# Cross-attention, shared feed-forward network and top-4 routed experts with capacity

A Trainium2 kernel in raw Bass, and a series of changes to it. Each change is traced through the code, then its result is given.

A token phase walks 128 tiles of 128 tokens through a software pipeline: at step n each engine handles the tile or the group of four tiles whose lag constant (`SCORES`, `MIX`, `X2`, `FFN_UP`, `TABLE` and so on) matches. PE does the matmuls, ACT and DVE the hi/lo splits and elementwise work, Pool some of the low-part subtractions and the scatters into `slot_table`, and SP the loads, stores and DMA transposes. An expert phase then loads the table into `idx_near` and `idx_far`, gathers rows of `x2aug`, runs the 32 experts and adds the weighted rows into `out`. Its buffers reuse the SBUF of the token phase. Every cross-engine order is a hand-written semaphore count.

## The inputs

The reference program's inputs, by name, type and shape:

~~~text
x: float32 [16, 1024, 512]
ctx_768: float32 [16, 64, 384]
L0_xattn_Wq: float32 [512, 512]
L0_xattn_Wk: float32 [384, 512]
L0_xattn_Wv: float32 [384, 512]
L0_xattn_Wo: float32 [512, 512]
L0_xattn_bo: float32 [512]
L0_ffn_gate_w: bfloat16 [32, 512]
L0_ffn_bias: float32 [32]
L0_ffn_W1: bfloat16 [32, 512, 256]
L0_ffn_W3: bfloat16 [32, 512, 256]
L0_ffn_W2: bfloat16 [32, 256, 512]
L0_ffn_sw1: bfloat16 [256, 512]
L0_ffn_sw3: bfloat16 [256, 512]
L0_ffn_sw2: bfloat16 [512, 256]
~~~

## The kernel

This version passes the check below. Parts that the changes do not touch are left out, as marked.

~~~python
import math
from contextlib import ExitStack
import concourse.bass as bass
from concourse import mybir
F32 = mybir.dt.float32
F32R = mybir.dt.float32r
F16 = mybir.dt.float16
BF16 = mybir.dt.bfloat16
I32 = mybir.dt.int32
U32 = mybir.dt.uint32
ALU = mybir.AluOpType
ACT = mybir.ActivationFunctionType
AX = mybir.AxisListType
P = 128
B, S, D = 16, 1024, 512
SKV, DC = 64, 384
H, DH = 8, 64
KD, KC = D // P, DC // P
PAIRS = H // 2
E, TOP, CAP, I = 32, 4, 512, 256
TOKENS = B * S
TILES = TOKENS // P
GROUPS = TILES // 4
TPB = S // P
SLOTS = E * CAP
KI = I // P
ROW = D + E
PAD = CAP
LINE = 16
EPS = 1e-5
SKIP = float(1 << 20)
TOPSLOT = float(1 << 22)
ABSENT, TAKEN = -3.0e38, 3.0e38
LN2 = math.log(2.0)
GUESS_SCALE, GUESS_BIAS = -0.5 * LN2 / 2.0 ** 23, 0.5 * LN2 * (127.0 - 0.0435)
CENTRE = 1.0 + 1.7e-4
EXPONENT = 0x7F800000
P_SCALE, M_TOP = 2.0 ** 12, 2.0 ** 14
XRING = 5
PAIRB = B // 2
X_LOAD, LN1_SUM, LN1_SQUARE, ROOTS, XT_LOAD, XT_SPLIT, SCORES, MIX, X1 = 2, 3, 4, 6, 6, 7, 8, 9, 10
X2, LOGITS, FFN_UP, FFN_DOWN = 13, 14, 17, 19
ROUTE, MEMBERS, SLOTS_AT, WEIGHTS, OUT, W_STORE, TABLE = 17, 18, 19, 20, 20, 21, 20
STEPS = TILES - 4 + TABLE + 4
NEWTON = 7
LAST = GROUPS - 1
DVE_LOWS = GROUPS - 2
LATER = 3
def at(n, lag):
    t = n - lag
    return t if 0 <= t < TILES else None
def group_at(n, lag):
    g = (n - lag) // 4
    return g if (n - lag) % 4 == 0 and 0 <= g < GROUPS else None
def pair_at(n, lag):
    q = (n - lag) // 2
    return q if (n - lag) % 2 == 0 and 0 <= q < TILES // 2 else None
def roots_at(n):
    k = (n - ROOTS) // 2
    return k if (n - ROOTS) % 2 == 0 and 0 <= k < TILES // 2 + LATER else None
def chunk_at(n, lag):
    b, j = divmod(n - lag, TPB)
    return (b, j) if 0 <= b < B else (None, None)
def kv_job(n):
    for bp in range(PAIRB):
        for q in range(2):
            if n == max(16 * bp - 1, 0) + 4 * q:
                return bp, q
    return None, None
def bound_job(n):
    for bp in range(PAIRB):
        if n == max(16 * bp - 1, 0) + 4 + (bp > 0):
            return bp
    return None
def kv_jobs_until(n):
    return sum(kv_job(m)[0] is not None for m in range(n + 1))
def after(eng, sem, count):
    if count > 0:
        eng.wait_ge(sem, count)
def build(nc, x, xT, ctxT, wqT, wk, wv, wo, bo, gateT, bias, w1, w3, w2, sw1T, sw3T, sw2T, out):
    x2aug = nc.dram_tensor("x2aug", (TOKENS + PAD, ROW), F32, kind="Internal").ap()
    table = nc.dram_tensor("slot_table", (SLOTS, LINE), I32, kind="Internal").ap()
    tokens_and_experts(nc, x, xT, ctxT, wqT, wk, wv, wo, bo, gateT, bias, w1, w3, w2, sw1T, sw3T, sw2T, out, x2aug, table)
def tokens_and_experts(nc, x, xT, ctxT, wqT, wk, wv, wo, bo, gateT, bias, w1, w3, w2, sw1T, sw3T, sw2T, out, x2aug, table):
    stack = ExitStack()
    with stack:
        ident = stack.enter_context(nc.sbuf_tensor("ident", [P, P], F32))
        memory = ExitStack()
        def sb(name, shape, dt):
            return memory.enter_context(nc.sbuf_tensor(name, shape, dt))
        def pb(name):
            return memory.enter_context(nc.psum_tensor(name, [P, 512], F32))
        def sem(name):
            return stack.enter_context(nc.semaphore(name))
# ... lines 95 to 159 left out
        over = sb("over", [P, 4, E], F32)
        x2t_h = sb("x2t_h", [P, 2, KD, 4 * P], F16)
        x2t_l = sb("x2t_l", [P, 2, KD, 4 * P], F16)
        hid = sb("hid", [P, 4 * P], F32)
        ht_h = sb("ht_h", [P, KI, 4 * P], F32R)
        ht_l = sb("ht_l", [P, KI, 4 * P], F32R)
        far_list = sb("far_list", [P, (E - NEAR) * CHUNKS * LINE], I32)
        tok = sb("tok", [P, TILES], I32)
        tok_line = sb("tok_line", [P, 2, 4, LINE], I32)
        slot = sb("slot", [P, 2, 4, TOP], I32)
        slot_f = sb("slot_f", [P, 4, 8], F32)
        wfull = sb("wfull", [P, 2, 4, E], F32)
        place = taken[:, :, 0:E]
        S_ps, O_ps, BOUND_ps = [pb("S_ps0"), pb("S_ps1")], pb("O_ps"), pb("BOUND_ps")
        PREP_ps, R_ps, G_ps, U_ps = pb("PREP_ps"), pb("R_ps"), pb("G_ps"), pb("U_ps")
        logit_ps = R_ps[:, 0:4 * E].rearrange("p (i e) -> p i e", i=4)
        rank_ps = R_ps[:, 4 * E:8 * E].rearrange("p (i e) -> p i e", i=4)
        kv_ps = PREP_ps[:, :].rearrange("p (q b j) -> p q b j", q=PAIRS, b=2)
        wk_loaded, wv_loaded, wo_loaded, wq_loaded = sem("wk_loaded"), sem("wv_loaded"), sem("wo_loaded"), sem("wq_loaded")
        bo_loaded, ffn_loaded, down_loaded, fill_stored = sem("bo_loaded"), sem("ffn_loaded"), sem("down_loaded"), sem("fill_stored")
        zero_set, fill_set, const_set, ident_set = sem("zero_set"), sem("fill_set"), sem("const_set"), sem("ident_set")
        head_set, mean_set, wq_ready, bo_hi_set, bo_ready = sem("head_set"), sem("mean_set"), sem("wq_ready"), sem("bo_hi_set"), sem("bo_ready")
        down_ready = sem("token_down_ready")
        zrow = xr[:, 8:10, :].rearrange("p a d -> p (a d)")[:, 0:ROW]
        fill = xr[:, 16:20, :].rearrange("p a d -> p (a d)")[:, 0:SLOTS // P * LINE].bitcast(I32)
        down_raw = xr[:, 11, :].bitcast(BF16).rearrange("p (c d) -> p c d", c=KI)
        bo_raw = xr[0:33, 12, :]
# ... lines 187 to 224 left out
        def prep_bank(b, j):
            if b:
                return PREP_ps
            return (PREP_ps, U_ps, G_ps, O_ps, U_ps, G_ps, O_ps, U_ps)[j]
        def x_pair(g, k):
            r = 4 * (g % XRING) + 2 * k
            return xr[:, r:r + 2, :]
        def x_tile(t):
            return xr[:, t % (4 * XRING), :]
# ... lines 234 to 236 left out
        with nc.Block() as block:
            @block.sync
            def _(sp):
                def load_context(bp):
                    for b in range(2):
                        sp.dma_start(ctx_sb[:, :, b, :], ctx_batches[2 * bp + b]).then_inc(ctx_loaded, 16)
# ... lines 243 to 252 left out
                def load_turned(t):
                    after(sp, xt_hi, t - 1)
                    after(sp, xt_lo, t - 1)
                    sp.dma_start(xt[:, t % 2, :, :], xT[t]).then_inc(xt_loaded[t % 2], 16)
                def set_up():
# ... lines 258 to 271 left out
                    sp.dma_start(up_sb[:, :, I:2 * I], sw3T.rearrange("(c p) i -> p c i", p=P)).then_inc(ffn_loaded, 16)
                    sp.dma_start(down_raw, sw2T.rearrange("(c p) d -> p c d", p=P)).then_inc(down_loaded, 16)
                    sp.wait_ge(zero_set, 1)
                    for r in range(TOKENS, TOKENS + PAD, P):
                        sp.dma_start(x2aug[r:r + P, :], zrow).then_inc(fill_stored, 16)
                        sp.dma_start(out[r:r + P, :], zrow[:, 0:D]).then_inc(fill_stored, 16)
                    sp.wait_ge(fill_set, 1)
                    sp.dma_start(table.rearrange("(e p c) l -> p e (c l)", e=E, p=P),
                                 fill.rearrange("p (e c) -> p e c", e=E)).then_inc(fill_stored, 16)
                def step(n):
                    t = at(n, XT_LOAD)
                    if t:
                        load_turned(t)
                    for bp in range(1, PAIRB):
                        if n == 16 * bp - 4:
                            sp.wait_ge(kv_done, bp * 2)
                            load_context(bp)
                    t = at(n, X2)
                    if t is not None:
                        sp.wait_ge(x2_done, t + 1)
                        sp.dma_start(x2_tiles[t][:, 0:D], x2[:, t % 2, :]).then_inc(x2_stored[t % 2], 16)
                        g, i = t // 4, t % 4
                        after(sp, u_done, g * 4 - 6)
                        for n_lo, part, turned in ((x2_hi, x2_h, x2t_h), (x2_lo, x2_l, x2t_l)):
                            sp.wait_ge(n_lo, t + 1)
                            sp.dma_start_transpose(turned[:, g % 2, :, i * P:(i + 1) * P], part[:, :]).then_inc(x2_turned, 16)
                    t = at(n, MIX)
                    if t is not None:
                        after(sp, o_done, t - 1)
                        for split, part, turned in ((p_hi, p_h, pt_h), (p_lo, p_l, pt_l)):
                            sp.wait_ge(split, t + 1)
                            sp.dma_start_transpose(turned[:, t % 2, :, :], part[:, :]).then_inc(p_turned, 16)
                    for k in range(2):
                        g = group_at(n, OUT + k)
                        if g is not None:
                            sp.wait_ge(g_free, g * 4 + 3 + k)
                            sp.wait_ge(u_free, g * 4 + 3 + k)
                            sp.dma_start(out_pairs[2 * g + k], x_pair(g, k)).then_inc(out_stored[g % XRING][k], 16)
                    q = pair_at(n, X_LOAD)
                    if q is not None and q >= 4:
                        load_tokens(q // 2, q % 2)
                    g = group_at(n, W_STORE)
                    if g is not None:
                        sp.wait_ge(w_ready, g + 1)
                        sp.dma_start(w_groups[g][:, :, D:ROW], wfull[:, g % 2]).then_inc(w_stored[g % 2], 16)
                    for e in range(EARLY_SETS):
                        if n == TILES + 8 + 2 * e:
                            sp.wait_ge(prep_done, B * 8)
                            load_weights(sp, e)
                    for e in range(EARLY_SETS, WEIGHT_SETS):
                        if n == TILES + 14 + (e - EARLY_SETS) // 3:
                            sp.wait_ge(scores_done, TILES)
                            sp.wait_ge(o_done, TILES)
                            load_weights(sp, e)
                set_up()
# ... lines 327 to 334 left out
            def _(pe):
# ... lines 336 to 351 left out
                def mix(t):
                    b = t // TPB
                    if t % TPB == 0:
                        pe.wait_ge(prep_hi, b * 8 + 8)
                        pe.wait_ge(prep_lo, b * 8 + 8)
                    pe.wait_ge(p_turned, t * 32 + 32)
                    after(pe, x1_done, t)
                    m = 0
                    for p in range(PAIRS):
                        for left, right in ((pt_h, m_h), (pt_h, m_l), (pt_l, m_h)):
                            last = pe.matmul(O_ps[:, :], left[:, t % 2, p, :], right[:, b % 2, p, :],
                                             start=(m == 0), stop=(m == 3 * PAIRS - 1))
                            m += 1
                    last.then_inc(o_done, 1)
                def logits(t):
                    g, i = t // 4, t % 4
# ... lines 368 to 397 left out
                def rank(g):
                    if g == 0:
                        pe.wait_ge(const_set, 9)
                    pe.wait_ge(member_done, g + 1)
                    after(pe, counted, 2 * g)
# ... lines 403 to 423 left out
                def prep_chunk(b, j):
# ... lines 425 to 427 left out
                    after(pe, prep_lo, evicted)
                    pe.wait_ge(kv_read, kv_jobs_until(b * 8 + j + 1) if b or j != KD - 1 else 1)
                    if j < KD:
                        if b == 0 and j == 0:
# ... lines 432 to 445 left out
                def bound_sum(bp):
                    if bp == 0:
                        pe.wait_ge(const_set, 9)
                    pe.wait_ge(bound_set, bp + 1)
                    after(pe, scale_step, bp * 5)
                    pe.matmul(BOUND_ps[:, 0:1], ones_f[:, :], bound[:, :], start=True, stop=True).then_inc(bound_done, 1)
                def step(n):
                    t = at(n, SCORES)
                    if t is not None:
                        scores(t)
                    t = at(n, X1)
                    if t is not None:
                        mix(t)
                    t = at(n, LOGITS)
                    if t is not None:
                        logits(t)
                    bp, q = kv_job(n)
                    if bp is not None:
                        kv(n, bp, q)
                    bp = bound_job(n - 1)
                    if bp is not None:
                        bound_sum(bp)
                    for c in range(2):
                        g = group_at(n, FFN_UP + c)
                        if g is not None:
                            after(pe, g_free, g * 4 + c)
                            up_half(G_ps, 0, g, c).then_inc(g_done, 1)
                            after(pe, u_free, g * 4 + c)
                            up_half(U_ps, I, g, c).then_inc(u_done, 1)
                    for j in range(2):
                        g = group_at(n, FFN_DOWN + j)
                        if g is not None:
                            if g == 0 and j == 0:
                                pe.wait_ge(down_ready, 1)
                            pe.wait_ge(ht_hi, g * 2 + 2)
                            pe.wait_ge(ht_lo, g * 2 + 2)
                            pe.wait_ge(g_free, g * 4 + 2 + j)
                            down_tile(G_ps, 2 * j).then_inc(g_done, 1)
                            pe.wait_ge(u_free, g * 4 + 2 + j)
                            down_tile(U_ps, 2 * j + 1).then_inc(u_done, 1)
                    b, j = chunk_at(n, 1)
                    if b is not None:
                        prep_chunk(b, j)
                    g = group_at(n, MEMBERS)
                    if g is not None:
                        rank(g)
# ... lines 492 to 502 left out
            def _(act):
# ... lines 504 to 539 left out
                def step(n):
# ... lines 541 to 577 left out
                    if m is not None:
                        if m == 0:
                            act.wait_ge(const_set, 9)
                        act.wait_ge(root, m * NEWTON + 1)
                        act.activation(rs[:, m % 2].rearrange("p w i -> p (w i)"), nt[:, 0, :].bitcast(I32), ACT.Exp,
                                       bias=guess_bias[:, :], scale=GUESS_SCALE).then_inc(guessed, 1)
                    t = at(n, MIX)
                    if t is not None:
                        act.wait_ge(prob_done, t + 1)
                        after(act, p_turned, t * 32)
                        act.activation(p_h[:, :], prob[:, t % 2, :, :].rearrange("p h j -> p (h j)"), ACT.Copy,
                                       scale=P_SCALE).then_inc(p_hi, 1)
                    t = at(n, SCORES)
                    if t is not None:
# ... lines 592 to 605 left out
                    if bp is not None:
                        if bp == 0:
                            act.wait_ge(zero_set, 3)
                        act.wait_ge(kv_done, bp * 2 + q + 1)
                        after(act, prep_done, bp * 16 - (4 if q == 0 else 0))
# ... lines 611 to 634 left out
                act.wait_ge(kv_done, PAIRB * 2)
                act.wait_ge(o_done, TILES)
                act.wait_ge(xt_lo, TILES)
                for r in range(2):
                    act.wait_ge(x2_stored[r], TILES // 2 * 16)
                    act.wait_ge(w_stored[r], GROUPS // 2 * 16)
                for r in range(XRING):
                    for k in range(2):
                        act.wait_ge(out_stored[r][k], len(range(r, GROUPS, XRING)) * 16)
                act.wait_ge(ident_set, 2)
                experts_scalar(act)
            @block.gpsimd
            def _(pool):
                def file(t, first, end):
                    if t is None:
                        return
                    g, i = t // 4, t % 4
                    if g == LAST:
                        return
                    if i == 0 and first == 0:
                        if g == 0:
                            pool.wait_ge(fill_stored, (2 * PAD // P + 1) * 16)
                            pool.wait_ge(const_set, 11)
                        pool.wait_ge(slots_ready, 2 * g + 2)
                        pool.sem_inc(passed, 1)
                    for q in range(first, end):
                        pool.indirect_dma_start(
                            table, bass.IndirectOffsetOnAxis(ap=slot[:, g % 2, i, q:q + 1], axis=0),
                            tok_line[:, g % 2, i, :], None, bounds_check=SLOTS - 1, oob_is_err=False).then_inc(scattered[g % 2], 16)
                def step(n):
                    t = at(n, XT_SPLIT)
                    if t is not None:
                        pool.wait_ge(xt_hi, t + 1)
                        after(pool, scores_done, t - 1)
                        pool.tensor_tensor(xt_l[:, t % 2, :, :], xt[:, t % 2, :, :], xt_h[:, t % 2, :, :].bitcast(F32),
                                           ALU.subtract).then_inc(xt_lo, 1)
                    for c in range(2):
                        g = group_at(n, FFN_UP + c + 1)
                        if g is not None and g < DVE_LOWS:
                            pool.wait_ge(ht_hi, g * 2 + c + 1)
                            after(pool, g_done, g * 4)
                            after(pool, u_done, g * 4)
                            pool.tensor_tensor(ht_l[:, c, :], hid[:, :], ht_h[:, c, :].bitcast(F32),
                                               ALU.subtract).then_inc(ht_lo, 1)
                    file(at(n, TABLE), 0, 2)
                    file(at(n, TABLE), 2, TOP)
                    t = at(n, SCORES)
                    if t is not None:
                        pool.wait_ge(rsum_done, t + 1)
                        pool.tensor_tensor(prob[:, t % 2, :, :], prob[:, t % 2, :, :],
                                           rsum[:, :].unsqueeze(2).to_broadcast([P, H, SKV]), ALU.mult).then_inc(prob_done, 1)
                pool.memset(zrow, 0.0).then_inc(zero_set, 1)
                pool.memset(kbd[:, :, :, :], 0.0).then_inc(zero_set, 1)
                pool.memset(vbd[:, :, :, :], 0.0).then_inc(zero_set, 1)
                pool.memset(ident[:, :], 0.0).then_inc(ident_set, 1)
                pool.wait_ge(ident_set, 1)
                pool.affine_select(out=ident[:, :], in_=ident[:, :], compare_op=ALU.not_equal, fill=1.0,
                                   base=0, pattern=[[-1, P]], channel_multiplier=1).then_inc(ident_set, 1)
                pool.iota(fill.rearrange("p (e c l) -> p e c l", e=E, l=LINE), [[0, E], [1, CAP // P], [0, LINE]], base=TOKENS,
                          channel_multiplier=CAP // P).then_inc(fill_set, 1)
                pool.memset(earlier[:, :], 0.0).then_inc(const_set, 1)
                pool.wait_ge(const_set, 1)
                pool.affine_select(out=earlier[:, :], in_=earlier[:, :], compare_op=ALU.is_ge, fill=1.0,
                                   base=0, pattern=[[-1, P]], channel_multiplier=1).then_inc(const_set, 1)
                pool.memset(ones[:, :], 1.0).then_inc(const_set, 1)
                pool.memset(first_slot[:, :], -TOPSLOT).then_inc(const_set, 1)
                pool.wait_ge(const_set, 4)
                pool.iota(first_slot[0:1, :], [[CAP, E]], base=0, channel_multiplier=0,
                          allow_small_or_imprecise_dtypes=True).then_inc(const_set, 1)
                pool.memset(before[:, :], 0.0).then_inc(const_set, 1)
                pool.memset(guess_bias[:, :], GUESS_BIAS).then_inc(const_set, 1)
                pool.memset(ones_f[:, :], 1.0).then_inc(const_set, 1)
                pool.memset(bo_max[:, :], 0.0).then_inc(const_set, 1)
                pool.iota(end_slot[:, :], [[CAP, E]], base=int(CAP - TOPSLOT), channel_multiplier=0,
                          allow_small_or_imprecise_dtypes=True).then_inc(const_set, 1)
                pool.iota(tok[:, :], [[P, TILES]], base=0, channel_multiplier=1).then_inc(const_set, 1)
                for n in range(STEPS):
                    step(n)
                def file_last(q):
                    if q == 0:
                        pool.wait_ge(slots_ready, 2 * LAST + 2)
                        pool.sem_inc(passed, 1)
                    for i in range(4):
                        pool.indirect_dma_start(
                            table, bass.IndirectOffsetOnAxis(ap=slot[:, LAST % 2, i, q:q + 1], axis=0),
                            tok_line[:, LAST % 2, i, :], None, bounds_check=SLOTS - 1, oob_is_err=False).then_inc(filed[q], 16)
                    if q == 1:
                        pool.wait_ge(o_done, TILES)
                        for r in range(2):
                            pool.wait_ge(x2_stored[r], TILES // 2 * 16)
# ... lines 725 to 728 left out
            def _(dve):
# ... lines 730 to 761 left out
                def v_bound(bp):
                    if bp == 0:
                        dve.wait_ge(const_set, 9)
                        dve.wait_ge(wo_loaded, 16)
                        dve.tensor_reduce(wo_max[:, :], wo_sb[:, :, :].rearrange("p q d -> p (q d)"), AX.X, ALU.max,
# ... lines 767 to 793 left out
                def gate(g, c):
                    dve.wait_ge(th_done, g * 2 + c + 1)
                    dve.scalar_tensor_tensor(hid[:, :], hid[:, :], 1.0, G_ps[:, :], ALU.add, ALU.mult).then_inc(g_free, 1)
                def hidden(g, c):
                    dve.wait_ge(u_done, g * 4 + c + 1)
                    dve.wait_ge(g_free, g * 4 + c + 1)
                    dve.tensor_tensor(hid[:, :], hid[:, :], U_ps[:, :], ALU.mult).then_inc(u_free, 1)
                def hidden_lo(g, c):
                    dve.wait_ge(ht_hi, g * 2 + c + 1)
                    after(dve, g_done, g * 4)
                    after(dve, u_done, g * 4)
                    dve.tensor_tensor(ht_l[:, c, :], hid[:, :], ht_h[:, c, :].bitcast(F32), ALU.subtract).then_inc(ht_lo, 1)
                def residual(g, j, bank, done, free):
                    o = x_tile(g * 4 + 2 * j + (1 if bank is U_ps else 0))
                    dve.wait_ge(done, g * 4 + 3 + j)
                    dve.scalar_tensor_tensor(o, bank[:, :], 0.5, o, ALU.mult, ALU.add).then_inc(free, 1)
                def route_sigmoid(g):
                    dve.wait_ge(lexp_plus, g + 1)
                    after(dve, weigh, g * 4)
                    dve.reciprocal(score[:, :, :], lexp[:, :, :]).then_inc(score_done, 1)
                def route_bias(g):
# ... lines 815 to 818 left out
                    dve.tensor_tensor(biased[:, :, 0:E], score[:, :, :],
                                      bias_sb[:, :].unsqueeze(1).to_broadcast([P, 4, E]), ALU.add).then_inc(biased_done, 1)
                def route_best(g):
                    dve.wait_ge(biased_done, g + 1)
# ... lines 823 to 826 left out
                def route_cut(g):
                    dve.wait_ge(best_done, g * 4 + 4)
                    dve.memset(best[:, :, TOP:8], ABSENT).then_inc(cut_done, 1)
                def route_mark(g):
                    dve.wait_ge(cut_done, g + 1)
# ... lines 832 to 835 left out
                def route_count(g):
                    if g:
                        dve.tensor_reduce(gsum[:, :], member[:, :, :].rearrange("p i e -> p e i"), AX.X,
                                          ALU.add).then_inc(counted, 1)
                def route_before(g):
                    if g:
                        dve.wait_ge(counted, g * 2 - 1)
                        dve.wait_ge(rank_done, g)
                        dve.tensor_tensor(before[:, :], before[:, :], gsum[:, :], ALU.add).then_inc(counted, 1)
# ... lines 845 to 866 left out
                def slot_over(g):
                    if g == 0:
                        dve.wait_ge(const_set, 11)
                    dve.wait_ge(rank_done, g + 1)
                    after(dve, spread, g * 4)
                    dve.tensor_tensor(over[:, :, :], rank_ps, end_slot[:, :].unsqueeze(1).to_broadcast([P, 4, E]),
                                      ALU.is_ge).then_inc(over_done, 1)
                def slot_rank(g):
                    dve.wait_ge(over_done, g + 1)
                    dve.scalar_tensor_tensor(place[:, :, :], over[:, :, :], -SKIP, rank_ps, ALU.mult,
                                             ALU.subtract).then_inc(rank_read, 1)
                def slot_place(g):
                    dve.wait_ge(rank_read, g + 1)
                    dve.tensor_tensor(over[:, :, :], place[:, :, :], member[:, :, :], ALU.mult).then_inc(placed, 1)
                def slot_spread(g):
                    dve.wait_ge(placed, g + 1)
                    after(dve, slots_ready, 2 * g)
                    dve.sem_inc(passed, 1)
                    for i in range(4):
                        dve.max(slot_f[:, i, :], over[:, i, :]).then_inc(spread, 1)
                def slot_list(g):
                    dve.wait_ge(spread, g * 4 + 4)
                    after(dve, scattered[g % 2], (g // 2) * 256)
                    dve.tensor_copy(tok_line[:, g % 2], tok[:, 4 * g:4 * g + 4].unsqueeze(2).to_broadcast([P, 4, LINE])).then_inc(slots_ready, 1)
                    dve.tensor_scalar(slot[:, g % 2, :, :], slot_f[:, :, 0:TOP], -1.0, TOPSLOT, ALU.mult,
                                      ALU.add).then_inc(slots_ready, 1)
                def step(n):
                    s8, s9, s10, s13 = at(n, SCORES), at(n, MIX), at(n, X1), at(n, X2)
                    early, members = group_at(n, ROUTE), group_at(n, MEMBERS)
                    slots, weights = group_at(n, SLOTS_AT), group_at(n, WEIGHTS)
# ... lines 897 to 946 left out
                    if s9 is not None:
                        dve.wait_ge(p_hi, s9 + 1)
                        after(dve, p_turned, s9 * 32)
                        dve.scalar_tensor_tensor(p_l[:, :], prob[:, s9 % 2, :, :].rearrange("p h j -> p (h j)"), P_SCALE,
                                                 p_h[:, :], ALU.mult, ALU.subtract).then_inc(p_lo, 1)
                    roots(n, 4)
                    if weights is not None:
# ... lines 954 to 958 left out
                    if s10 is not None:
                        dve.wait_ge(o_done, s10 + 1)
                        c = s10 // (2 * TPB)
                        dve.wait_ge(scale_step, c * 5 + 5)
# ... lines 963 to 999 left out
                        slot_over(members)
                        slot_rank(members)
                dve.memset(mv[:, :, :, :, :], 1.0).then_inc(mv_set, 1)
                dve.memset(head0[:, :].bitcast(F32), 0.0)
                dve.memset(bo_parts[:, :].bitcast(F32), 0.0).then_inc(head_set, 1)
                dve.memset(biased[:, :, :], ABSENT)
                dve.wait_ge(head_set, 1)
                dve.wait_ge(mv_set, 1)
                dve.memset(head0[0:1, 0:DH].bitcast(F32), 1.0)
                dve.memset(head0[32:33, 0:DH].bitcast(F32), 1.0).then_inc(head_set, 1)
                dve.wait_ge(wq_loaded, 16)
                dve.tensor_reduce(mean_q, wqc[:, :, :], AX.X, ALU.add).then_inc(mean_set, 1)
                dve.wait_ge(mean_set, 1)
# ... lines 1013 to 1017 left out
                for n in range(STEPS):
                    if n == 3:
                        dve.wait_ge(const_set, 9)
                        dve.wait_ge(bo_loaded, 32)
                        dve.tensor_reduce(bo_max[0:1, :], bo_raw[0:1, :], AX.X, ALU.max,
# ... lines 1023 to 1028 left out
                dve.wait_ge(u_done, GROUPS * 4)
                dve.wait_ge(o_done, TILES)
                dve.wait_ge(xt_lo, TILES)
                for r in range(2):
# ... lines 1033 to 1036 left out
                        dve.wait_ge(out_stored[r][k], len(range(r, GROUPS, XRING)) * 16)
                experts_vector(dve)
CHUNKS = CAP // P
RING = 6
TURNED = 2
WEIGHT_SETS, EARLY_SETS = 10, 4
NEAR = 12
GATHER, TURN, UP, DOWN, SCATTER = 0, 1, 2, 3, 5
def expert_steps(step):
    for n in range(E + SCATTER):
        step(lambda lag, n=n: n - lag if 0 <= n - lag < E else None)
def experts(nc, stack, ident, w1, w3, w2, out, x2aug, table):
    def sb(name, shape, dt):
        return stack.enter_context(nc.sbuf_tensor(name, shape, dt))
    def pb(name):
        return stack.enter_context(nc.psum_tensor(name, [P, 512], F32))
    def sem(name):
        return stack.enter_context(nc.semaphore(f"experts_{name}"))
    up_w = sb("up_w", [P, 4, KD, 2 * I], BF16)
    down_raw = sb("down_raw", [P, 4, KI, D], BF16)
    ident_r = sb("ident_r", [P, P], F32R)
    down_w = sb("down_w", [P, 2, KI, D], F32R)
    idx_near = sb("idx_near", [P, NEAR, CHUNKS, LINE], I32)
    weights_rest = sb("weights_rest", [P, 3072 - 128 - 2048 - NEAR * CHUNKS * LINE], F32)
    up_more = sb("up_more", [P, WEIGHT_SETS - EARLY_SETS, KD, 2 * I], BF16)
    down_more = sb("down_more", [P, WEIGHT_SETS - EARLY_SETS, KI, D], BF16)
    rows = sb("rows", [P, RING, CHUNKS, ROW], F32R)
    xe_h = sb("xe_h", [P, TURNED, KD, CAP], F16)
    xe_l = sb("xe_l", [P, TURNED, KD, CAP], F16)
    the = sb("the", [P, 2, CAP], F32)
    gte = sb("gte", [P, 2, CAP], F32)
    hie = sb("hie", [P, 2, CAP], F32)
    he_h = sb("he_h", [P, 2, KI, CAP], F32R)
    he_l = sb("he_l", [P, 2, KI, CAP], F32R)
    ye = sb("ye", [P, 4, CHUNKS, D], F32)
    idx_far = sb("idx_far", [P, E - NEAR, CHUNKS, LINE], I32)
    TE_ps = [pb(f"TE_ps{n}") for n in range(2)]
    GE_ps = [pb(f"GE_ps{n}") for n in range(KI)]
    UE_ps = [pb(f"UE_ps{n}") for n in range(KI)]
    YE_ps = [pb(f"YE_ps{n}") for n in range(2)]
    idx_loaded, idx_rest = [sem(f"idx_loaded{q}") for q in range(TOP)], sem("idx_rest")
    set_loaded = [sem(f"set_loaded{n}") for n in range(WEIGHT_SETS)]
    gathered = [sem(f"gathered{n}") for n in range(RING)]
    first_rows = [sem(f"first_rows{n}") for n in range(CHUNKS)]
    added = sem("added")
    passed = sem("passed")
    ident_ready = sem("ident_ready")
    t_done, t_hi, t_lo = sem("t_done"), sem("t_hi"), sem("t_lo")
    ge_done, ue_done, y_done = sem("ge_done"), sem("ue_done"), sem("y_done")
    down_ready, the_done, he_hi = sem("down_ready"), sem("the_done"), sem("he_hi")
    gte_done, hie_done, he_lo, y_read = sem("gte_done"), sem("hie_done"), sem("he_lo"), sem("y_read")
    up_src = [w.rearrange("e (c p) i -> e p c i", p=P) for w in (w1, w3)]
    down_src = w2.rearrange("e (c p) d -> e p c d", p=P)
    table_src = table.rearrange("(e p c) l -> p e c l", e=E, p=P)
    def index(e, c):
        return idx_near[:, e, c, 0:1] if e < NEAR else idx_far[:, e - NEAR, c, 0:1]
    def up_set(e):
        r = e % WEIGHT_SETS
        return up_w[:, r] if r < EARLY_SETS else up_more[:, r - EARLY_SETS]
    def down_set(e):
        r = e % WEIGHT_SETS
        return down_raw[:, r] if r < EARLY_SETS else down_more[:, r - EARLY_SETS]
    def load_weights(sp, e):
        r = e % WEIGHT_SETS
        if e >= WEIGHT_SETS:
            sp.wait_ge(ue_done, 2 * (e - WEIGHT_SETS) + 2)
        for n in range(2):
            sp.dma_start(up_set(e)[:, :, n * I:(n + 1) * I], up_src[n][e]).then_inc(set_loaded[r], 16)
        if e >= WEIGHT_SETS:
            sp.wait_ge(down_ready, e - WEIGHT_SETS + 1)
        sp.dma_start(down_set(e), down_src[e]).then_inc(set_loaded[r], 16)
    def experts_sync(sp, filed):
        for q in range(TOP):
            sp.wait_ge(filed[q], 64)
            to = q + 1 if q < TOP - 1 else NEAR
            sp.dma_start(idx_near[:, q:to, :, :], table_src[:, q:to, :, :]).then_inc(idx_loaded[q], 16)
        sp.dma_start(idx_far[:, :, :, :], table_src[:, NEAR:E, :, :]).then_inc(idx_rest, 16)
        for e in range(WEIGHT_SETS, E):
            load_weights(sp, e)
    def experts_gpsimd(pool, file_last, out_stored):
        def gather(e):
            r = e % RING
            if e < TOP:
                pool.wait_ge(idx_loaded[e], 16)
                pool.sem_inc(passed, 1)
            if e == NEAR:
                pool.wait_ge(idx_rest, 16)
                pool.sem_inc(passed, 1)
            if e == RING - 1:
                for landed_rows, count in out_stored:
                    pool.wait_ge(landed_rows, count)
                pool.sem_inc(passed, 1)
            if e >= RING:
                pool.wait_ge(y_read, (e - RING + 1) * CHUNKS)
                pool.sem_inc(passed, 1)
            for c in range(CHUNKS):
                landed = gathered[r] if e else first_rows[c]
                pool.indirect_dma_start(
                    rows[:, r, c, :].bitcast(F32), None, x2aug,
                    bass.IndirectOffsetOnAxis(ap=index(e, c), axis=0),
                    bounds_check=TOKENS + PAD - 1, oob_is_err=False).then_inc(landed, 16)
        def scatter(e):
            if e:
                pool.wait_ge(added, e * 64)
                pool.sem_inc(passed, 1)
            for c in range(CHUNKS):
                pool.wait_ge(y_read, e * CHUNKS + c + 1)
                pool.sem_inc(passed, 1)
                pool.indirect_dma_start(
                    out, bass.IndirectOffsetOnAxis(ap=index(e, c), axis=0),
                    ye[:, e % 4, c, :], None, bounds_check=TOKENS + PAD - 1, oob_is_err=True,
                    compute_op=ALU.add).then_inc(added, 16)
        def step(at):
            e = at(SCATTER)
            if e is not None:
                scatter(e)
            e = at(GATHER)
            if e is not None:
                gather(e)
                if e + 2 < TOP:
                    file_last(e + 2)
        file_last(0)
        file_last(1)
        expert_steps(step)
        pool.wait_ge(added, E * 64)
    def experts_tensor(pe):
# ... lines 1163 to 1170 left out
        def up(e, c):
            if c == 0:
                pe.wait_ge(set_loaded[e % WEIGHT_SETS], (e // WEIGHT_SETS) * 48 + 48)
                pe.wait_ge(t_hi, e * CHUNKS + CHUNKS)
                pe.wait_ge(t_lo, e * CHUNKS + CHUNKS)
            if e:
                pe.wait_ge(gte_done, (e - 1) * 2 + c + 1)
# ... lines 1178 to 1181 left out
        def turn(e, i):
# ... lines 1183 to 1186 left out
            if e * CHUNKS + i >= 2:
                pe.wait_ge(t_hi, e * CHUNKS + i - 1)
                pe.wait_ge(t_lo, e * CHUNKS + i - 1)
            for kc in range(KD):
                last = pe.transpose(TE_ps[i % 2][:, kc * P:(kc + 1) * P].bitcast(F32R),
                                    rows[:, e % RING, i, kc * P:(kc + 1) * P], ident_r[:, :])
            last.then_inc(t_done, 1)
        def down(e, i):
# ... lines 1195 to 1198 left out
            if e * CHUNKS + i >= 2:
                pe.wait_ge(y_read, e * CHUNKS + i - 1)
            n = 0
            for c in range(KI):
# ... lines 1203 to 1206 left out
            last.then_inc(y_done, 1)
        def step(at):
            t, u, d = at(TURN), at(UP), at(DOWN)
            if u is not None:
                up(u, 0)
            if d is not None:
                down(d, 0)
            if t is not None:
                turn(t, 0)
            if d is not None:
                down(d, 1)
            if t is not None:
                turn(t, 1)
                turn(t, 2)
            if u is not None:
                up(u, 1)
            if t is not None:
                turn(t, 3)
            if d is not None:
                down(d, 2)
                down(d, 3)
        pe.wait_ge(ident_ready, 1)
        expert_steps(step)
    def experts_scalar(act):
        def tanh(e, c):
            act.wait_ge(ge_done, e * 2 + c + 1)
            if e:
                act.wait_ge(gte_done, (e - 1) * 2 + c + 1)
            act.activation(the[:, c, :], GE_ps[c][:, :], ACT.Tanh, scale=0.5).then_inc(the_done, 1)
        def widen_down(e):
            act.wait_ge(set_loaded[e % WEIGHT_SETS], (e // WEIGHT_SETS) * 48 + 48)
            if e >= 2:
                act.wait_ge(y_done, (e - 2) * CHUNKS + CHUNKS)
            act.activation(down_w[:, e % 2, :, :], down_set(e), ACT.Copy).then_inc(down_ready, 1)
        def hidden_hi(e, c):
            act.wait_ge(hie_done, e * 2 + c + 1)
            if e >= 2:
                act.wait_ge(y_done, (e - 2) * CHUNKS + CHUNKS)
            act.activation(he_h[:, e % 2, c, :], hie[:, c, :], ACT.Copy).then_inc(he_hi, 1)
        def turned_hi(e, i):
            act.wait_ge(t_done, e * CHUNKS + i + 1)
            if e >= TURNED:
                act.wait_ge(ue_done, (e - TURNED) * 2 + 2)
            act.activation(xe_h[:, e % TURNED, :, i * P:(i + 1) * P],
                           TE_ps[i % 2][:, :].rearrange("p (c t) -> p c t", c=KD), ACT.Copy).then_inc(t_hi, 1)
        def step(at):
            t, u = at(TURN), at(UP)
            if u is not None:
                tanh(u, 0)
                hidden_hi(u, 0)
            if t is not None:
                turned_hi(t, 0)
                turned_hi(t, 1)
                turned_hi(t, 2)
            if u is not None:
                tanh(u, 1)
                widen_down(u)
            if t is not None:
                turned_hi(t, 3)
            if u is not None:
                hidden_hi(u, 1)
        act.activation(ident_r[:, :], ident[:, :], ACT.Copy).then_inc(ident_ready, 1)
        expert_steps(step)
    def experts_vector(dve):
# ... lines 1271 to 1282 left out
        def hidden_lo(e, c):
            dve.wait_ge(he_hi, e * 2 + c + 1)
            dve.tensor_tensor(he_l[:, e % 2, c, :], hie[:, c, :], he_h[:, e % 2, c, :].bitcast(F32),
                              ALU.subtract).then_inc(he_lo, 1)
        def turned_lo(e, i):
            dve.wait_ge(t_hi, e * CHUNKS + i + 1)
            dst = (slice(None), e % TURNED, slice(None), slice(i * P, (i + 1) * P))
            dve.tensor_tensor(xe_l[dst], TE_ps[i % 2][:, :].rearrange("p (c t) -> p c t", c=KD), xe_h[dst],
                              ALU.subtract).then_inc(t_lo, 1)
        def weighted(e, i):
            if i == 0 and e >= 4:
                dve.wait_ge(added, (e - 3) * 64)
            dve.wait_ge(y_done, e * CHUNKS + i + 1)
            w = rows[:, e % RING, i, :].bitcast(F32)[:, D + e:D + e + 1]
            dve.tensor_scalar(ye[:, e % 4, i, :], YE_ps[i % 2][:, :], w, None, ALU.mult).then_inc(y_read, 1)
        def step(at):
            t, u, d = at(TURN), at(UP), at(DOWN)
            if u is not None:
                gate(u, 0)
                hidden(u, 0)
            if d is not None:
                weighted(d, 0)
            if u is not None:
                hidden_lo(u, 0)
            if t is not None:
                turned_lo(t, 0)
            if d is not None:
                weighted(d, 1)
            if t is not None:
                turned_lo(t, 1)
                turned_lo(t, 2)
            if u is not None:
                gate(u, 1)
                hidden(u, 1)
            if t is not None:
                turned_lo(t, 3)
            if d is not None:
                weighted(d, 2)
            if u is not None:
                hidden_lo(u, 1)
            if d is not None:
                weighted(d, 3)
        expert_steps(step)
    return load_weights, experts_sync, experts_gpsimd, experts_tensor, experts_scalar, experts_vector
def kernel(**inputs):
# ... lines 1328 to 1330 left out
    def plain(name):
        return np.asarray(inputs[name])
# ... lines 1333 to 1353 left out
    args = [nc.dram_tensor(n, a.shape, mybir.dt.from_np(a.dtype), kind="ExternalInput").ap() for n, a in arrays.items()]
    out = nc.dram_tensor("out", (TOKENS + PAD, D), F32, kind="ExternalOutput").ap()
# ... lines 1356 to 1359 left out
~~~

## The check

Each version is built for the chip and then run in the instruction-level simulator with its race detector on. The run must end, and the outputs must be finite and agree with the reference within bounds. A version can fail by a data race (a PSUM bank conflict among them), a semaphore race, a deadlock, NaN or inf, wrong values, a read of memory that it has not written, or a refusal by the build. The simulator fills memory that was never written with NaN and refuses most reads of bytes that still belong to an earlier tile.

## Change 1, to the kernel above

~~~diff
--- before.py
+++ after.py
@@ -177,7 +177,7 @@
         kv_ps = PREP_ps[:, :].rearrange("p (q b j) -> p q b j", q=PAIRS, b=2)
         wk_loaded, wv_loaded, wo_loaded, wq_loaded = sem("wk_loaded"), sem("wv_loaded"), sem("wo_loaded"), sem("wq_loaded")
         bo_loaded, ffn_loaded, down_loaded, fill_stored = sem("bo_loaded"), sem("ffn_loaded"), sem("down_loaded"), sem("fill_stored")
-        zero_set, fill_set, const_set, ident_set = sem("zero_set"), sem("fill_set"), sem("const_set"), sem("ident_set")
+        zero_set, line_set, const_set, ident_set = sem("zero_set"), sem("line_set"), sem("const_set"), sem("ident_set")
         head_set, mean_set, wq_ready, bo_hi_set, bo_ready = sem("head_set"), sem("mean_set"), sem("wq_ready"), sem("bo_hi_set"), sem("bo_ready")
         down_ready = sem("token_down_ready")
         zrow = xr[:, 8:10, :].rearrange("p a d -> p (a d)")[:, 0:ROW]
@@ -275,7 +275,7 @@
                     for r in range(TOKENS, TOKENS + PAD, P):
                         sp.dma_start(x2aug[r:r + P, :], zrow).then_inc(fill_stored, 16)
                         sp.dma_start(out[r:r + P, :], zrow[:, 0:D]).then_inc(fill_stored, 16)
-                    sp.wait_ge(fill_set, 1)
+                    sp.wait_ge(zero_set, 4)
                     sp.dma_start(table.rearrange("(e p c) l -> p e (c l)", e=E, p=P),
                                  fill.rearrange("p (e c) -> p e c", e=E)).then_inc(fill_stored, 16)
                 def step(n):
@@ -286,6 +286,12 @@
                         if n == 16 * bp - 4:
                             sp.wait_ge(kv_done, bp * 2)
                             load_context(bp)
+                    t = at(n, MIX)
+                    if t is not None:
+                        after(sp, o_done, t - 1)
+                        for split, part, turned in ((p_hi, p_h, pt_h), (p_lo, p_l, pt_l)):
+                            sp.wait_ge(split, t + 1)
+                            sp.dma_start_transpose(turned[:, t % 2, :, :], part[:, :]).then_inc(p_turned, 16)
                     t = at(n, X2)
                     if t is not None:
                         sp.wait_ge(x2_done, t + 1)
@@ -295,12 +301,6 @@
                         for n_lo, part, turned in ((x2_hi, x2_h, x2t_h), (x2_lo, x2_l, x2t_l)):
                             sp.wait_ge(n_lo, t + 1)
                             sp.dma_start_transpose(turned[:, g % 2, :, i * P:(i + 1) * P], part[:, :]).then_inc(x2_turned, 16)
-                    t = at(n, MIX)
-                    if t is not None:
-                        after(sp, o_done, t - 1)
-                        for split, part, turned in ((p_hi, p_h, pt_h), (p_lo, p_l, pt_l)):
-                            sp.wait_ge(split, t + 1)
-                            sp.dma_start_transpose(turned[:, t % 2, :, :], part[:, :]).then_inc(p_turned, 16)
                     for k in range(2):
                         g = group_at(n, OUT + k)
                         if g is not None:
@@ -691,7 +691,7 @@
                 pool.affine_select(out=ident[:, :], in_=ident[:, :], compare_op=ALU.not_equal, fill=1.0,
                                    base=0, pattern=[[-1, P]], channel_multiplier=1).then_inc(ident_set, 1)
                 pool.iota(fill.rearrange("p (e c l) -> p e c l", e=E, l=LINE), [[0, E], [1, CAP // P], [0, LINE]], base=TOKENS,
-                          channel_multiplier=CAP // P).then_inc(fill_set, 1)
+                          channel_multiplier=CAP // P).then_inc(zero_set, 1)
                 pool.memset(earlier[:, :], 0.0).then_inc(const_set, 1)
                 pool.wait_ge(const_set, 1)
                 pool.affine_select(out=earlier[:, :], in_=earlier[:, :], compare_op=ALU.is_ge, fill=1.0,
~~~

The iota of `fill` now counts on `zero_set` in place of `fill_set`, and SP issues the `p_h`/`p_l` transposes before the `x2` store and transposes of a step. Two things are to be checked: whether `p_hi` and `p_lo` can reach their counts without the `x2_stored` and `x2_turned` increments now issued after them, and whether each `zero_set` count still stands for the writes its waiter needs.

In step n SP's `MIX` block takes tile n−9 and its `X2` block tile n−13. The `p_h` writer waits on `act.wait_ge(prob_done, t + 1)` and `after(act, p_turned, t * 32)`; the `p_l` writer waits on `p_hi` and the same `p_turned` count. Pool raises `prob_done` for that tile at lag `SCORES` = 8, step n−1, and `t * 32` needs two transposes per tile only up to tile n−10, which SP issued in step n−1. PE first calls `logits` on tile n−13 at step n+1, behind `mix` on tile n−9, which is the order in which SP now issues them. A rewrite of `x2`, `x2_h` or `x2_l` for tile n−13 needs the increments of tiles up to n−14, which SP issued in earlier steps. So `p_hi` and `p_lo` reach their counts first.

Pool raises `zero_set` after the memsets of `zrow`, `kbd` and `vbd`, then after the iota. The Trainium skill's GPSIMD page has each core finish its share of one instruction before the next, and completion needs all eight cores, so count k covers the first k writes. SP's 1 covers `zrow`, ACT's 3 covers `kbd` and `vbd`, and SP's 4 covers `fill`.

Verdict: it passes the check.

Result: the version passed the check.

## Change 2, on top of change 1

~~~diff
--- before.py
+++ after.py
@@ -286,12 +286,6 @@
                         if n == 16 * bp - 4:
                             sp.wait_ge(kv_done, bp * 2)
                             load_context(bp)
-                    t = at(n, MIX)
-                    if t is not None:
-                        after(sp, o_done, t - 1)
-                        for split, part, turned in ((p_hi, p_h, pt_h), (p_lo, p_l, pt_l)):
-                            sp.wait_ge(split, t + 1)
-                            sp.dma_start_transpose(turned[:, t % 2, :, :], part[:, :]).then_inc(p_turned, 16)
                     t = at(n, X2)
                     if t is not None:
                         sp.wait_ge(x2_done, t + 1)
@@ -301,6 +295,12 @@
                         for n_lo, part, turned in ((x2_hi, x2_h, x2t_h), (x2_lo, x2_l, x2t_l)):
                             sp.wait_ge(n_lo, t + 1)
                             sp.dma_start_transpose(turned[:, g % 2, :, i * P:(i + 1) * P], part[:, :]).then_inc(x2_turned, 16)
+                    t = at(n, MIX)
+                    if t is not None:
+                        after(sp, o_done, t - 1)
+                        for split, part, turned in ((p_hi, p_h, pt_h), (p_lo, p_l, pt_l)):
+                            sp.wait_ge(split, t + 1)
+                            sp.dma_start_transpose(turned[:, t % 2, :, :], part[:, :]).then_inc(p_turned, 16)
                     for k in range(2):
                         g = group_at(n, OUT + k)
                         if g is not None:
@@ -887,7 +887,7 @@
                 def slot_list(g):
                     dve.wait_ge(spread, g * 4 + 4)
                     after(dve, scattered[g % 2], (g // 2) * 256)
-                    dve.tensor_copy(tok_line[:, g % 2], tok[:, 4 * g:4 * g + 4].unsqueeze(2).to_broadcast([P, 4, LINE])).then_inc(slots_ready, 1)
+                    dve.tensor_copy(tok_line[:, g % 2, :, 0:1], tok[:, 4 * g:4 * g + 4].unsqueeze(2)).then_inc(slots_ready, 1)
                     dve.tensor_scalar(slot[:, g % 2, :, :], slot_f[:, :, 0:TOP], -1.0, TOPSLOT, ALU.mult,
                                       ALU.add).then_inc(slots_ready, 1)
                 def step(n):
@@ -1003,6 +1003,8 @@
                 dve.memset(head0[:, :].bitcast(F32), 0.0)
                 dve.memset(bo_parts[:, :].bitcast(F32), 0.0).then_inc(head_set, 1)
                 dve.memset(biased[:, :, :], ABSENT)
+                dve.memset(tok_line[:, :, :, :], 0).then_inc(line_set, 1)
+                dve.wait_ge(line_set, 1)
                 dve.wait_ge(head_set, 1)
                 dve.wait_ge(mv_set, 1)
                 dve.memset(head0[0:1, 0:DH].bitcast(F32), 1.0)
~~~

SP's `p_h`/`p_l` transposes go back behind the `x2` ones, and `slot_list` writes only word 0 of each `tok_line` line, the rest being zeroed once at the start under `line_set`. Two things are to be checked: whether that memset is ordered before every `slot_list` write and every scatter that reads `tok_line`, and whether every reader of `slot_table` entries uses word 0 alone.

`dve.memset(tok_line[:, :, :, :], 0)` covers all 2·4·16 = 128 words and stands ahead of DVE's `for n in range(STEPS)`. The next line, `dve.wait_ge(line_set, 1)`, holds DVE until that memset has completed, so each later `slot_list` copy into `tok_line[:, g % 2, :, 0:1]` follows it. `slot_list` raises `slots_ready` twice per group. `file` waits for `2 * g + 2` and `file_last` for `2 * LAST + 2`, so every scatter follows both the zeros and word 0. A half is rewritten only behind `(g // 2) * 256` on `scattered[g % 2]`: 16 scatters of 16 for each earlier group of that parity.

A scatter moves one 16-word line per partition, now the token number and fifteen zeros. SP loads whole lines into `idx_near` and `idx_far`. Both `gather` and `scatter` take their offsets from `index(e, c)`, which returns `[..., c, 0:1]`, word 0. Unfilled lines carry the iota's value in word 0 too. SP's transposes stand in the printed kernel's order.

Verdict: it passes the check.

Result: the version passed the check.

## Change 3, to the kernel above

~~~diff
--- before.py
+++ after.py
@@ -649,8 +649,6 @@
                     if t is None:
                         return
                     g, i = t // 4, t % 4
-                    if g == LAST:
-                        return
                     if i == 0 and first == 0:
                         if g == 0:
                             pool.wait_ge(fill_stored, (2 * PAD // P + 1) * 16)
@@ -670,7 +668,7 @@
                                            ALU.subtract).then_inc(xt_lo, 1)
                     for c in range(2):
                         g = group_at(n, FFN_UP + c + 1)
-                        if g is not None and g < DVE_LOWS:
+                        if g is not None:
                             pool.wait_ge(ht_hi, g * 2 + c + 1)
                             after(pool, g_done, g * 4)
                             after(pool, u_done, g * 4)
~~~

The change removes the `g == LAST` return from `file` and the `g < DVE_LOWS` limit from the Pool engine's `ht_l` subtraction. Two things are to be checked: whether each half of `ht_l` has one writer per group, with `ht_lo` raised once for it, and whether every scatter of the last group into `table` is ordered before the index loads, which wait on `filed`.

`DVE_LOWS = GROUPS - 2` is 30 of 32 groups. PE waits `pe.wait_ge(ht_lo, g * 2 + 2)`, which is 64 for group 31. Under the old limit Pool supplied 30·2 = 60, and the other printed writer, DVE's `hidden_lo`, the last four, for groups 30 and 31. Pool now also subtracts into `ht_l[:, c, :]` for those groups, from step 4·30 + 18 = 138 on. Both bodies wait on `ht_hi` at `g * 2 + c + 1` and on `g_done` and `u_done` at `g * 4`. Neither waits on `ht_lo`, so the same counts release both, and the two engines write one half of `ht_l` with no order between them. `ht_lo` also rises twice per half, reaching 62 after two writes of half 0, the count PE takes for both halves of group 30.

In `file`, group 31 is now scattered at steps 144 to 147, counted on `scattered[1]`, and again by `file_last`. The index loads in `experts_sync` wait on `filed[q]`, which does not count the first set. That double scatter comes after step 138; the write race on `ht_l` is met first.

Verdict: it fails with a data race.

Result: the version failed with a data race.

~~~text
RaceCondition: Single-core race (core 0)
WRITE(ht_l) without proper synchronization with prior op WRITE(ht_l) which is Pool instruction #811, but this WRITE is only synchronized with Pool instructions through #802.
Prior Instruction I-22402 :  PL TensorTensor wait:S[u_done]>=120 out=[dt.float32r@ht_l_set:[[1024, 128], [1, 512]]] in=[dt.float32@hid_set:[[512, 128], [1, 512]], dt.float32@ht_h_set:[[1024, 128], [1, 512]]] op=AluOpType.subtract  update:S[ht_lo]++1
Current Instruction I-30502 : DVE TensorTensor wait:S[u_done]>=120 out=[dt.float32r@ht_l_set:[[1024, 128], [1, 512]]] in=[dt.float32@hid_set:[[512, 128], [1, 512]], dt.float32@ht_h_set:[[1024, 128], [1, 512]]] op=AluOpType.subtract  update:S[ht_lo]++1
~~~
